# A change to a kernel

A Trainium2 kernel in raw Bass. Each change is traced through the code before it is run; then its result is given, and at the end why.

## The inputs

From the reference program:

~~~python
kernel_name = 'mk_gnn_resnorm_d1_gnn_r8_35aaa1'
_drawn_inputs = setup_inputs
def setup_inputs(seed: int=0):
    np.random.seed(seed)
    _w = jnp.asarray
    def _rec_inputs():
        import jax
        import jax.numpy as jnp
        _gk = jax.random.key(seed)
        x = -0.0005121 + 1.001 * jax.random.normal(jax.random.fold_in(_gk, 1), (6250, 64), jnp.float32)
        src = jax.random.randint(jax.random.fold_in(_gk, 2), (200000,), 0, 6250, jnp.int32)
        dst = jax.random.randint(jax.random.fold_in(_gk, 3), (200000,), 0, 6250, jnp.int32)
        _o = jnp.argsort(dst, stable=True)
        src = src[_o]
        dst = dst[_o]
        edge_attr_64 = -9.77346e-05 + 0.999888 * jax.random.normal(jax.random.fold_in(_gk, 12), (200000, 64), jnp.float32)
        return (x, src, dst, edge_attr_64)
    x, src, dst, edge_attr_64 = _rec_inputs()
    def _L0_gnn_setup():
        import jax, jax.numpy as jnp
        import numpy as np
        N_NODES = 6250
        N_EDGES = 100000
        D_EDGE = 64
        D_NODE = 64
        D_IN = 2 * D_EDGE + D_NODE
        D_HID = 256
        D_OUT = 64
        key = jax.random.key(seed)
        ks = jax.random.split(key, 6)
        node_feat = jax.random.normal(ks[0], (N_NODES, D_NODE), dtype=jnp.float32)
        edge_feat = jax.random.normal(ks[1], (N_EDGES, D_EDGE), dtype=jnp.float32)
        senders = jax.random.randint(ks[2], (N_EDGES,), 0, N_NODES, dtype=jnp.int32)
        receivers = jax.random.randint(ks[3], (N_EDGES,), 0, N_NODES, dtype=jnp.int32)
        W1 = jax.random.normal(ks[4], (D_IN, D_HID), dtype=jnp.float32) * (1.0 / np.sqrt(D_IN))
        b1 = jnp.zeros((D_HID,), dtype=jnp.float32)
        W2 = jax.random.normal(ks[5], (D_HID, D_OUT), dtype=jnp.float32) * (1.0 / np.sqrt(D_HID))
        b2 = jnp.zeros((D_OUT,), dtype=jnp.float32)
        return {'node_feat': node_feat, 'edge_feat': edge_feat, 'senders': senders, 'receivers': receivers, 'W1': W1, 'b1': b1, 'W2': W2, 'b2': b2}
    _L0_gnn_all = _L0_gnn_setup()
    _L0_gnn_in = {k: v for k, v in _L0_gnn_all.items() if k in ('W1', 'b1', 'W2', 'b2')}
    del _L0_gnn_all
    return {'x': x, 'src': src, 'dst': dst, 'edge_attr_64': edge_attr_64, 'L0_gnn_W1': _L0_gnn_in['W1'], 'L0_gnn_b1': _L0_gnn_in['b1'], 'L0_gnn_W2': _L0_gnn_in['W2'], 'L0_gnn_b2': _L0_gnn_in['b2']}
def setup_inputs(seed=0):
    import zlib
    import numpy as np
    out = dict(_drawn_inputs(seed))
    spreads = {'L0_gnn_b1': (0.0, 0.355), 'L0_gnn_b2': (0.0, 0.281)}
    factors = {}
    for name, (base, spread) in spreads.items():
        noise = np.random.default_rng([zlib.crc32(name.encode()), seed]).standard_normal(out[name].shape)
        drawn = base * np.exp(spread * noise) if base else spread * noise
        out[name] = jnp.asarray(drawn.astype(out[name].dtype))
    for name, factor in factors.items():
        out[name] = (out[name] * factor).astype(out[name].dtype)
    return out
~~~

## The kernel

This version passes the check below. Parts that the changes do not touch are left out, as marked.

~~~python
from contextlib import ExitStack
import concourse.bass as bass
from concourse import mybir
from concourse.alu_op_type import AluOpType as ALU
N_NODES = 6250
N_EDGES = 200000
D = 64
D_HID = 256
P = 128
EPS = 1e-05
COLS = 16
QUAD = 4
QUADS = COLS // QUAD
CHUNK = P * COLS
N_CHUNKS = -(-N_EDGES // CHUNK)
LAST_EDGES = N_EDGES - (N_CHUNKS - 1) * CHUNK
LAST_PARTS = LAST_EDGES // COLS
PAD = CHUNK - LAST_EDGES
PAIRS = N_CHUNKS // 2
assert N_CHUNKS % 2 == 0 and LAST_EDGES % COLS == 0 and PAD <= LAST_EDGES
OUT_TABLES = 4
TABLE_ROWS = 6400
SPARE = N_NODES
ZERO_TIMES = 5
assert TABLE_ROWS >= N_NODES + P and TABLE_ROWS % P == 0
NT = N_NODES // P
N_TILES = NT + 1
REST = N_NODES - NT * P
GT = 4
assert NT % (2 * GT) == 0
SHARE = 5
SHARE_FROM = COLS - SHARE
GROUP_BLOCKS = 7
GROUP_NODES = GROUP_BLOCKS * P
NODE_GROUPS = -(-N_NODES // GROUP_NODES)
UNITS = 4
SHARE_CHUNKS = N_CHUNKS - 2 - NODE_GROUPS * UNITS
SHARE_PAIRS = SHARE_CHUNKS // 2
UNIT_TILES = SHARE_CHUNKS // UNITS
SLOT_W = 3 * D + 2
OH_BUFS = 6
assert SHARE_CHUNKS % 2 == 0 and SHARE_CHUNKS % UNITS == 0
assert NODE_GROUPS * GROUP_NODES <= TABLE_ROWS
ALL_TABLES = OUT_TABLES + 1
CODE = 0x3000
POW = 60
def build(nc, x, src, dst, edges, w1, b1, w2, b2, consts, out):
    fp32 = mybir.dt.float32
    bf16 = mybir.dt.bfloat16
    i32 = mybir.dt.int32
    i16 = mybir.dt.int16
    ACT = mybir.ActivationFunctionType
    AX = mybir.AxisListType
    fp16 = mybir.dt.float16
    out_tab = nc.dram_tensor("out_tables", (ALL_TABLES * TABLE_ROWS, D), fp32, kind="Internal").ap()
    slot_tab = nc.dram_tensor("slot_tiles", (NODE_GROUPS, P, SHARE_CHUNKS * SLOT_W), bf16, kind="Internal").ap()
    in_tab = nc.dram_tensor("in_table", (TABLE_ROWS, D), fp32, kind="Internal").ap()
    with ExitStack() as ctx:
        def sb(name, shape, dt=fp32):
            return ctx.enter_context(nc.sbuf_tensor(name, shape, dt))
        def ps(name, shape):
            return ctx.enter_context(nc.psum_tensor(name, shape, fp32))
        def sem(name):
            return ctx.enter_context(nc.semaphore(name))
        cst = sb("cst", [P, 3 * P + 3 + GROUP_NODES + 2 * NODE_GROUPS + 1])
        ident = cst[:, 0:P]
        iota = cst[:, P:2 * P]
        weight = cst[:, 2 * P:2 * P + 1]
        unweight = cst[:, 2 * P + 1:2 * P + 2]
        part_no = cst[:, 2 * P + 2:2 * P + 3]
        above = cst[:, 2 * P + 3:3 * P + 3]
        iota_group = cst[:, 3 * P + 3:3 * P + 3 + GROUP_NODES]
        group_first = cst[:, 3 * P + 3 + GROUP_NODES:3 * P + 3 + GROUP_NODES + NODE_GROUPS + 1]
        group_slot = cst[:, 3 * P + 4 + GROUP_NODES + NODE_GROUPS:3 * P + 4 + GROUP_NODES + 2 * NODE_GROUPS]
        iota_h = sb("iota_h", [P, GROUP_NODES], fp16)
        above_bf = sb("above_bf", [P, P], bf16)
        nothing = sb("nothing", [P, 6 * D], bf16)
        ones_bf = sb("ones_bf", [P, P], bf16)
        slot = sb("slot", [P, SHARE_CHUNKS + 1, SHARE])
        share_nodes = sb("share_nodes", [P, SHARE_CHUNKS, SHARE, 2], bf16)
        fullest = sb("fullest", [P, 1])
        spare_row = sb("spare_row", [P, 1])
        ident_bf = sb("ident_bf", [P, P], bf16)
        ones = sb("ones", [P, P])
        zeros = sb("zeros", [P, 1, TABLE_ROWS // P // ZERO_TIMES * D])
        rows_i = [None, sb("rows_i1", [N_CHUNKS, CHUNK], i32)]
        rows_code = [sb(f"rows_code{n}", [N_CHUNKS, CHUNK], i16) for n in range(2)]
        cols_code = [sb(f"cols_code{n}", [P, N_CHUNKS, COLS], i16) for n in range(2)]
        cols_f = [sb(f"cols_f{n}", [P, N_CHUNKS, COLS]) for n in range(2)]
        lowest = sb("lowest", [N_CHUNKS, 1])
        highest = sb("highest", [N_CHUNKS, 1])
        wide = sb("wide", [N_CHUNKS, 1])
        diag = sb("diag", [N_CHUNKS, N_CHUNKS])
        base = sb("base", [P, N_CHUNKS])
        off_base = sb("off_base", [P, N_CHUNKS])
        win_at = sb("win_at", [1, 1 + N_CHUNKS], i32)
        shift = sb("shift", [P, 1])
        flag_i = sb("flag_i", [P, 1], i32)
        feat = [sb(f"feat{b}", [P, COLS, D]) for b in range(2)]
        rest = [sb(f"rest{b}", [P, COLS, D]) for b in range(2)]
        parts = [sb(f"parts{b}", [P, COLS, 1 + SLOT_W], bf16) for b in range(2)]
        iota_bf = sb("iota_bf", [P, P], bf16)
        same = [sb(f"same{b}", [P, QUAD, P], bf16) for b in range(2)]
        onehot = [sb(f"onehot{b}", [P, QUAD, P], bf16) for b in range(2)]
        rel = [sb(f"rel{b}", [P, COLS]) for b in range(2)]
        payload = [sb(f"payload{b}", [P, COLS, D]) for b in range(2)]
        weights = [sb(f"weights{b}", [P, COLS]) for b in range(2)]
        win_sum = [sb(f"win_sum{b}", [P, D]) for b in range(2)]
        aggT = sb("aggT", [2 * D, TABLE_ROWS])
        repeated = sb("repeated", [P, COLS])
        target = [sb(f"target{b}", [P, COLS], i32) for b in range(2)]
        with ExitStack() as early:
            def sb_early(name, shape, dt=fp32):
                return early.enter_context(nc.sbuf_tensor(name, shape, dt))
            rows_i[0] = sb_early("rows_i0", [N_CHUNKS, CHUNK], i32)
            rows_f = [sb_early(f"rows_f{n}", [N_CHUNKS, CHUNK]) for n in range(2)]
            from_group = sb_early("from_group", [P, SHARE_CHUNKS, SHARE, NODE_GROUPS + 1], bf16)
            in_group = sb_early("in_group", [P, SHARE_CHUNKS, SHARE, NODE_GROUPS], bf16)
            before = sb_early("before", [P, SHARE_CHUNKS, SHARE + 1, NODE_GROUPS], bf16)
            place = sb_early("place", [P, SHARE_CHUNKS, SHARE, NODE_GROUPS])
            first_slot = sb_early("first_slot", [P, SHARE_CHUNKS, NODE_GROUPS])
            node_i = sb_early("node_i", [P, SHARE_CHUNKS, SHARE], i32)
            node_hi_i = sb_early("node_hi_i", [P, SHARE_CHUNKS, SHARE], i32)
        with ExitStack() as middle:
            def sb_middle(name, shape, dt=fp32):
                return middle.enter_context(nc.sbuf_tensor(name, shape, dt))
            to_slot = [sb_middle(f"to_slot{b}", [P, SHARE, GROUP_NODES], bf16) for b in range(2)]
            slots_out = [sb_middle(f"slots_out{b}", [P, NODE_GROUPS, SLOT_W], bf16) for b in range(2)]
            slots_in = [sb_middle(f"slots_in{b}", [P, UNIT_TILES, SLOT_W], bf16) for b in range(2)]
            to_node = [sb_middle(f"to_node{k}", [P, GROUP_NODES], bf16) for k in range(OH_BUFS)]
            slot_rel = [sb_middle(f"slot_rel{b}", [P, UNIT_TILES]) for b in range(2)]
            group_sum = sb_middle("group_sum", [P, GROUP_BLOCKS, D])
        with ExitStack() as late:
            def sb_late(name, shape, dt=fp32):
                return late.enter_context(nc.sbuf_tensor(name, shape, dt))
            tabs = [sb_late(f"tabs{b}", [P, ALL_TABLES, GT * D]) for b in range(2)]
            xT = [sb_late(f"xT{b}", [D, GT * P]) for b in range(2)]
            y = sb_late("y", [P, GT, D])
            y_sum = sb_late("y_sum", [P, GT, D])
            hid = [sb_late(f"hid{b}", [P, 2, GT * P]) for b in range(2)]
        room = sb("room", [P, 13700])
        w1io = sb("w1io", [P, D_HID])
        w1x = sb("w1x", [D, D_HID])
        w2s = sb("w2s", [P, 2, 2 * D])
        b1s = sb("b1s", [P, 2])
        b2s = sb("b2s", [P, D])
        xs = sb("xs", [P, N_TILES, D])
        bank = [ps(f"bank{n}", [P, 512]) for n in range(8)]
        ps_nodes = bank[0]
        ps_pay = bank[1]
        ps_win = bank[2]
        ps_winT = bank[3][0:D, 0:P]
        ps_share = bank[4:8]
        s_cst = sem("s_cst")
        s_row = [sem(f"s_row{n}") for n in range(2)]
        s_w = sem("s_w")
        s_x = sem("s_x")
        s_xz = sem("s_xz")
        s_one = sem("s_one")
        s_zero = sem("s_zero")
        s_pad = sem("s_pad")
        s_pre = sem("s_pre")
        s_tp = sem("s_tp")
        s_te = sem("s_te")
        s_b = sem("s_b")
        s_f = [sem(f"s_f{n}") for n in range(2)]
        s_codes = sem("s_codes")
        s_feat = [sem(f"s_feat{b}") for b in range(2)]
        s_hi = sem("s_hi")
        s_rest = sem("s_rest")
        s_mid = sem("s_mid")
        s_lo = sem("s_lo")
        s_nodes = sem("s_nodes")
        s_same = sem("s_same")
        s_hot = sem("s_hot")
        s_rel = sem("s_rel")
        s_pay = sem("s_pay")
        s_quad = sem("s_quad")
        s_ev = sem("s_ev")
        s_wsum = sem("s_wsum")
        s_wT = sem("s_wT")
        s_wadd = sem("s_wadd")
        s_rep = sem("s_rep")
        s_tgt = sem("s_tgt")
        s_free = sem("s_free")
        s_tab = [sem(f"s_tab{k}") for k in range(OUT_TABLES)]
        s_in = sem("s_in")
        s_inl = sem("s_inl")
        s_in_ready = sem("s_in_ready")
        s_inT = sem("s_inT")
        s_ranks = sem("s_ranks")
        s_nodes_in = sem("s_nodes_in")
        s_to_slot = sem("s_to_slot")
        s_slot = sem("s_slot")
        s_slot_ev = sem("s_slot_ev")
        s_slot_out = [sem(f"s_slot_out{b}") for b in range(2)]
        s_slot_in = [sem(f"s_slot_in{b}") for b in range(2)]
        s_slot_rel = sem("s_slot_rel")
        s_to_node = sem("s_to_node")
        s_tile = sem("s_tile")
        s_sums = sem("s_sums")
        s_flush = sem("s_flush")
        s_share_out = sem("s_share_out")
        s_tail = sem("s_tail")
        s_ina = sem("s_ina")
        s_agg = sem("s_agg")
        GROUPS = NT // GT
        x_out = [sb(f"x_out{b}", [P, GT, 2 * D]) for b in range(2)]
        stats = sb("stats", [P, GT, 6])
        mv = sb("mv", [P, GT, 2])
        var_eps = sb("var_eps", [P, GT])
        minus_half = sb("minus_half", [P, GT])
        in_now = sb("in_now", [P, D])
        rstd = sb("rstd", [P, GT])
        s_load = [sem(f"s_load{b}") for b in range(2)]
        s_sum = sem("s_sum")
        s_xg = sem("s_xg")
        s_nt = sem("s_nt")
        s_cat = sem("s_cat")
        s_h = sem("s_h")
        s_relu = sem("s_relu")
        s_o = sem("s_o")
        s_y = sem("s_y")
        s_yb = sem("s_yb")
        s_st = sem("s_st")
        s_ag = sem("s_ag")
        s_mv = sem("s_mv")
        s_rs = sem("s_rs")
        s_ln = sem("s_ln")
        s_out = sem("s_out")
        PRE_FLAG = 25
        W_LOADS = 5
        block = ctx.enter_context(nc.Block())
        class Mode:
            def __init__(self, n, cols=COLS, window=False, share=False, sums=False, only=0):
                self.n, self.cols, self.window, self.share, self.sums, self.only = n, cols, window, share, sums, only
                self.quads = [(QUAD * q, min(QUAD, cols - QUAD * q)) for q in range(-(-cols // QUAD))]
        SHARING = Mode(0, SHARE_FROM, window=True, share=True)
        SUMMING = Mode(0, window=True, sums=True)
        PLAIN = Mode(0, window=True)
        BY_DST = Mode(1)
        SHARE_BY_SRC = Mode(0, only=SHARE_FROM)
        SHARE_QUADS = len(SHARING.quads)
        assert SHARE_QUADS % 2 == 1
        def quad_no(c, mode):
            return SHARE_QUADS * c if mode is SHARING else QUADS * c - (QUADS - SHARE_QUADS) * SHARE_CHUNKS
        def quad_buf(q, b, mode):
            return (b + q) % 2 if mode is SHARING else q % 2
        def main_loop(e, pair, before_group=None, after_group=None):
            with e.Fori(0, SHARE_PAIRS) as i:
                pair(i, SHARING, None)
            with e.Fori(0, NODE_GROUPS) as g:
                if before_group:
                    before_group(g)
                with e.Fori(0, UNITS // 2) as k:
                    pair(g * (UNITS // 2) + k + SHARE_PAIRS, SUMMING, (g, k))
                if after_group:
                    after_group(g)
            pair(PAIRS - 1, PLAIN, None)
        row_view = [v[0:(N_CHUNKS - 1) * CHUNK].rearrange("(c k) -> c k", k=CHUNK) for v in (src, dst)]
        ROUNDS = -(-NODE_GROUPS // 2)
        SLOT_PARTS = [(0, 6), (6, 12), (12, UNIT_TILES)]
        PRE_RANKS = 20
        def unit_tiles(q):
            return range(UNIT_TILES * q // QUADS, UNIT_TILES * (q + 1) // QUADS)
        TB = 5
        TBATCH = [(n, a, min(a + TB, COLS)) for n in range(2) for a in range(0, COLS, TB)]
        BATCHES = len(TBATCH) // 2
        def tiles_of(t, g, lead=0):
            if isinstance(g, int) and g == GROUPS:
                return t[lead + NT * P:lead + (NT + 1) * P, :]
            return t[bass.ds(g * (GT * P) + lead, GT * P), :].rearrange("(p t) d -> p (t d)", t=GT)
        def tiles_in(g):
            return 1 if isinstance(g, int) and g == GROUPS else GT
        def tile_cols(t, g, n):
            return t[:, bass.ds(g * GT, n), :]
        def all_groups(e, group):
            with e.Fori(0, GROUPS // 2 - 2) as j:
                for b in range(2):
                    group(j, 2 * j + b, b)
            for g in range(GROUPS - 4, GROUPS + 1):
                group(g // 2, g, g % 2)
        @block.sync
        def _(e):
            for n, v in enumerate((src, dst)):
                full = (N_CHUNKS - 1) // 16 * 16
                e.dma_start(rows_i[n][0:full, :], row_view[n][0:full, :]).then_inc(s_row[n], 16)
                e.dma_start(rows_i[n][full:N_CHUNKS - 1, :], row_view[n][full:, :]).then_inc(s_row[n], 16)
                last = v[(N_CHUNKS - 1) * CHUNK:N_EDGES].rearrange("(a k) -> a k", a=1)
                e.dma_start(rows_i[n][N_CHUNKS - 1:N_CHUNKS, 0:LAST_EDGES], last).then_inc(s_row[n], 16)
                e.dma_start(rows_i[n][N_CHUNKS - 1:N_CHUNKS, LAST_EDGES:CHUNK],
                            last[:, LAST_EDGES - PAD:LAST_EDGES]).then_inc(s_row[n], 16)
            def load_chunks(pair, first_chunk, last_pair):
                for b in range(2):
                    c = first_chunk + b
                    e.wait_ge(s_rest, c + 1)
                    if last_pair and b == 1:
                        e.wait_ge(s_pad, 1 if first_chunk == N_CHUNKS - 2 else 2)
                        at, parts_of = (N_CHUNKS - 1) * CHUNK, ((0, P // 2), (P // 2, LAST_PARTS))
                    else:
                        at, parts_of = (2 * pair + b) * CHUNK, ((0, P // 2), (P // 2, P))
                    for lo, hi in parts_of:
                        e.dma_start(feat[b][lo:hi, :, :],
# ... lines 304 to 321 left out
            with e.Fori(0, SHARE_PAIRS) as i:
                load_pair(i, SHARING, None)
            with e.Fori(0, NODE_GROUPS) as g:
                with e.Fori(0, UNITS // 2) as k:
                    load_pair(g * (UNITS // 2) + k + SHARE_PAIRS, SUMMING, (g, k))
# ... lines 327 to 338 left out
            def load_group(g, b):
                n = tiles_in(g)
                for k in range(ALL_TABLES):
                    e.dma_start(tabs[b][:, k, 0:n * D], tiles_of(out_tab, g, k * TABLE_ROWS)).then_inc(s_load[b], 16)
            def group(j, g, b):
                if not isinstance(g, int) or g + 2 <= GROUPS:
                    e.wait_ge(s_sum, g + 1)
                    load_group(g + 2, b)
            e.wait_ge(s_agg, 1)
            e.wait_ge(s_share_out, 16 * (NODE_GROUPS + 1))
            e.wait_ge(s_tail, 3)
            load_group(0, 0)
# ... lines 351 to 358 left out
            def clear(table, s):
                e.dma_start(table.rearrange("(p t r) d -> p t (r d)", p=P, t=ZERO_TIMES),
                            zeros[:, :, :].to_broadcast([P, ZERO_TIMES, zeros.shape[2]])).then_inc(s, 16)
# ... lines 362 to 364 left out
            def uses(k, cols):
                return len(range(k, cols, OUT_TABLES))
# ... lines 367 to 390 left out
            def add_pair(i, mode, at):
                for b in range(2):
                    add_chunk(2 * i + b, b, mode)
# ... lines 394 to 407 left out
            def group(j, g, b):
                e.wait_ge(s_ag, g + 1)
                e.nop(nofuse=True)
                e.tensor_tensor(rstd[:, 0:tiles_in(g)], var_eps[:, 0:tiles_in(g)], minus_half[:, 0:tiles_in(g)],
                                ALU.pow).then_inc(s_rs, 1)
                e.wait_ge(s_ln, g + 1)
                if isinstance(g, int) and g == GROUPS:
                    e.dma_start(out[NT * P:N_NODES, :], xs[0:REST, NT, :]).then_inc(s_out, 16)
                else:
                    e.dma_start(tiles_of(out, g), tile_cols(xs, g, GT).rearrange("p r d -> p (r d)")).then_inc(s_out, 16)
# ... lines 418 to 420 left out
        def _(e):
# ... lines 422 to 442 left out
            def split_hi(i, c, b):
                e.wait_ge(s_feat[b], 32 * (i + 1))
                e.wait_ge(s_quad, QUADS * c + 1)
                e.activation(parts[b][:, :, 1:1 + D], feat[b][:, :, :], ACT.Copy).then_inc(s_hi, 1)
            def split_mid(c, b):
                e.wait_ge(s_rest, c + 3)
                e.activation(parts[b][:, :, 1 + D:1 + 2 * D], rest[b][:, :, :], ACT.Copy).then_inc(s_mid, 1)
            def slots(i, c, b, mode, rounds):
                for r in rounds if mode.share else []:
                    if r == 0:
                        e.wait_ge(s_slot_out[b], 32 * (i + 1))
                    e.wait_ge(s_slot, ROUNDS * c + r + 1)
                    n = min(2, NODE_GROUPS - 2 * r)
                    e.activation(slots_out[b][:, 2 * r:2 * r + n, :],
                                 ps_share[r % 2][:, 0:n * SLOT_W].rearrange("p (g w) -> p g w", w=SLOT_W),
                                 ACT.Copy).then_inc(s_slot_ev, 1)
            def chunk(i, c, b, mode, ahead):
                if ahead:
                    split_hi(i + b, c + 1, 1 - b)
                if mode.share:
                    e.activation(parts[b][:, SHARE_FROM:COLS, 1 + 3 * D:1 + SLOT_W],
                                 share_nodes[:, bass.ds(c, 1), :, :].rearrange("p a k w -> p (a k) w"),
                                 ACT.Copy).then_inc(s_nodes_in, 1)
                for q, (t, n) in enumerate(mode.quads):
                    if q < 2:
                        e.wait_ge(s_free, 2 * c + 1 + q)
                    e.wait_ge(s_pay, quad_no(c, mode) + q + 1)
                    quad = ps_pay[:, 0:n * (D + 1)].rearrange("p (t d) -> p t d", d=D + 1)
                    e.activation(payload[b][:, t:t + n, :], quad[:, :, 1:D + 1], ACT.Copy)
                    e.activation(weights[b][:, t:t + n], quad[:, :, 0], ACT.Copy).then_inc(s_ev, 1)
                    if ahead and q == 0:
                        split_mid(c + 1, 1 - b)
                    slots(i, c, b, mode, [q])
                slots(i, c, b, mode, range(len(mode.quads), ROUNDS))
                if mode.share:
                    for lo, hi in ((0, NODE_GROUPS // 2 + 1), (NODE_GROUPS // 2 + 1, NODE_GROUPS)):
                        e.wait_ge(s_slot_ev, ROUNDS * c + -(-hi // 2) + 2)
                        e.dma_start(slot_tab[lo:hi, :, bass.ds(c * SLOT_W, SLOT_W)].rearrange("g p w -> p g w"),
                                    slots_out[b][:, lo:hi, :]).then_inc(s_slot_out[b], 16)
            def chunk_pair(i, mode, at):
                for b in range(2):
                    chunk(i, 2 * i + b, b, mode, mode is not PLAIN or b == 0)
            def store_group(g):
                e.wait_ge(s_flush, g + 2)
                e.dma_start(out_tab[bass.ds(g * GROUP_NODES + OUT_TABLES * TABLE_ROWS, GROUP_NODES), :].rearrange(
                    "(a p) d -> p a d", p=P), group_sum[:, :, :]).then_inc(s_share_out, 16)
            def prologue(pair):
                split_hi(pair, 2 * pair, 0)
                split_mid(2 * pair, 0)
            prologue(0)
            main_loop(e, chunk_pair, after_group=store_group)
            e.wait_ge(s_pre, PRE_FLAG)
            again = e.value_load(flag_i[0:1, 0:1], min_val=0, max_val=1)
            with e.If(again > 0):
                prologue(PAIRS)
                with e.Fori(PAIRS, 2 * PAIRS - 1) as i:
                    chunk_pair(i, BY_DST, None)
                for b in range(2):
                    chunk(2 * PAIRS - 1, 4 * PAIRS - 2 + b, b, BY_DST, b == 0)
                prologue(2 * PAIRS)
                with e.Fori(2 * PAIRS, 2 * PAIRS + SHARE_PAIRS - 1) as i:
                    chunk_pair(i, SHARE_BY_SRC, None)
                for b in range(2):
                    chunk(2 * PAIRS + SHARE_PAIRS - 1, 2 * (2 * PAIRS + SHARE_PAIRS - 1) + b, b, SHARE_BY_SRC, b == 0)
            e.sem_inc(s_tail, 1)
            def out_of_transposes(g, b):
                n = tiles_in(g) * P
                e.wait_ge(s_nt, g + 1)
                e.activation(aggT[D:2 * D, bass.ds(g * (GT * P), n)], bank[b][D:2 * D, 0:n], ACT.Copy)
                e.activation(xT[b][:, 0:n], bank[b][0:D, 0:n], ACT.Copy).then_inc(s_cat, 1)
            def group(j, g, b):
                n = tiles_in(g) * P
                e.wait_ge(s_o, g + 1)
                for m in range(2):
                    e.wait_ge(s_h, 2 * g + m + 1)
                    e.activation(hid[b][:, m, 0:n], bank[4 + m][:, 0:n], ACT.Relu,
                                 bias=b1s[:, m:m + 1]).then_inc(s_relu, 1)
                if not isinstance(g, int) or g < GROUPS:
                    out_of_transposes(g + 1, 1 - b)
            e.wait_ge(s_w, 16 * W_LOADS)
            out_of_transposes(0, 0)
            all_groups(e, group)
        @block.vector
        def _(e):
            steps = [0]
            def step(ins):
                steps[0] += 1
                ins.then_inc(s_pre, 1)
                e.wait_ge(s_pre, steps[0])
            e.memset(zeros[:, :, :], 0.0).then_inc(s_zero, 1)
            e.memset(ones[:, :], 1.0).then_inc(s_one, 1)
            e.memset(xs[96:P, NT, :], 0.0).then_inc(s_xz, 1)
            e.memset(minus_half[:, :], -0.5)
            e.memset(w2s[:, :, D:2 * D], 0.0)
            step(e.memset(win_at[:, :], 0))
            for s, first in ((s_wsum, 1), (s_wadd, 1), (s_rest, 2), (s_y, 2), (s_o, 2), (s_quad, QUADS + 1),
                             (s_tile, 2 * UNIT_TILES + 1), (s_slot_ev, 2), (s_flush, 1), (s_share_out, 16),
                             (s_slot_out[0], 32), (s_slot_out[1], 32)):
                e.sem_inc(s, first)
            e.wait_ge(s_row[0], 64)
            step(e.tensor_scalar(rows_code[0][:, :], rows_i[0][:, :], CODE, None, ALU.add))
            e.wait_ge(s_cst, 16)
            e.tensor_copy(ident_bf[:, :], ident).then_inc(s_one, 1)
            e.tensor_copy(iota_bf[:, :], iota)
            e.tensor_copy(iota_h[:, :], iota_group)
            e.tensor_copy(above_bf[:, :], above)
            e.memset(ones_bf[:, :], 1.0)
            e.memset(slot[:, SHARE_CHUNKS, :], -1.0)
            e.memset(nothing[:, :], 0.0)
            e.memset(before[:, :, 0, :], 0.0).then_inc(s_one, 1)
            for b in range(2):
                e.tensor_copy(parts[b][:, :, 0], weight.to_broadcast([P, COLS])).then_inc(s_one, 1)
            e.tensor_scalar(spare_row[:, :], part_no, float(SPARE), None, ALU.add).then_inc(s_one, 1)
            e.wait_ge(s_row[1], 64)
            step(e.tensor_reduce(lowest[:, :], rows_i[1][:, :], AX.X, ALU.min))
            step(e.tensor_reduce(highest[:, :], rows_i[1][:, :], AX.X, ALU.max))
            step(e.tensor_tensor(wide[:, :], highest[:, :], lowest[:, :], ALU.subtract))
            step(e.tensor_scalar(wide[:, :], wide[:, :], P - 0.5, None, ALU.is_gt))
            step(e.tensor_scalar(diag[:, :], ident[0:N_CHUNKS, 0:N_CHUNKS], lowest[:, 0:1], None, ALU.mult))
            e.wait_ge(s_b, 1)
            step(e.tensor_copy(base[:, :], bank[4][:, 0:N_CHUNKS]))
            step(e.tensor_copy(win_at[:, 1:], bank[4][0:1, 0:N_CHUNKS]))
            step(e.tensor_scalar(shift[:, :], bank[5][:, 0:1], 0.5, None, ALU.is_gt))
            e.wait_ge(s_te, BATCHES)
            e.wait_ge(s_one, 6)
            step(e.tensor_scalar(cols_code[0][:, :, :], cols_f[0][:, :, :], float(CODE), None, ALU.add))
            share = cols_f[0][:, 0:SHARE_CHUNKS, SHARE_FROM:COLS]
            whole = [P, SHARE_CHUNKS * SHARE]
            step(e.tensor_copy(node_i[:, :, :], share))
            step(e.tensor_scalar(node_hi_i[:, :, :], node_i[:, :, :], 0x1F80, None, ALU.bitwise_and))
            e.tensor_copy(share_nodes[:, :, :, 0], node_hi_i[:, :, :])
            e.tensor_tensor(share_nodes[:, :, :, 1], node_i[:, :, :], node_hi_i[:, :, :], ALU.subtract)
            for k in range(SHARE):
                last = e.tensor_tensor(
                    from_group[:, :, k, :],
                    cols_f[0][:, 0:SHARE_CHUNKS, SHARE_FROM + k:SHARE_FROM + k + 1].to_broadcast(
                        [P, SHARE_CHUNKS, NODE_GROUPS + 1]),
                    group_first.rearrange("p (a g) -> p a g", a=1).to_broadcast([P, SHARE_CHUNKS, NODE_GROUPS + 1]),
                    ALU.is_ge)
            step(last)
            step(e.tensor_tensor(in_group[:, :, :, :].rearrange("p c k g -> p (c k) g"),
                                 from_group[:, :, :, 0:NODE_GROUPS].rearrange("p c k g -> p (c k) g"),
                                 from_group[:, :, :, 1:].rearrange("p c k g -> p (c k) g"), ALU.subtract))
            for k in range(SHARE):
                step(e.tensor_tensor(before[:, :, k + 1, :], before[:, :, k, :], in_group[:, :, k, :], ALU.add))
            e.wait_ge(s_ranks, 1)
            ranks = bank[6][:, 0:SHARE_CHUNKS * NODE_GROUPS].rearrange("p (c g) -> p c g", g=NODE_GROUPS)
            step(e.tensor_tensor(first_slot[:, :, :], ranks, group_slot.rearrange("p (a g) -> p a g", a=1).to_broadcast(
                [P, SHARE_CHUNKS, NODE_GROUPS]), ALU.add))
            step(e.tensor_reduce(fullest[:, :], bank[7][:, 0:SHARE_CHUNKS * NODE_GROUPS], AX.X, ALU.max))
            step(e.tensor_scalar(fullest[:, :], fullest[:, :], P + 0.5, None, ALU.is_gt))
            step(e.tensor_tensor(shift[:, :], shift[:, :], fullest[:, :], ALU.max))
            step(e.tensor_copy(flag_i[:, :], shift[:, :]))
            assert steps[0] == PRE_FLAG, steps
            step(e.tensor_scalar(shift[:, :], shift[:, :], float(1 << 14), None, ALU.mult))
            for k in range(SHARE):
                last = e.tensor_tensor(place[:, :, k, :], before[:, :, k, :], first_slot[:, :, :], ALU.add)
            step(last)
            step(e.tensor_tensor(place[:, :, :, :].rearrange("p c k g -> p (c k g)"),
                                 place[:, :, :, :].rearrange("p c k g -> p (c k g)"),
                                 in_group[:, :, :, :].rearrange("p c k g -> p (c k g)"), ALU.mult))
            step(e.tensor_reduce(slot[:, 0:SHARE_CHUNKS, :].rearrange("p c k -> p (c k)"),
                                 place[:, :, :, :].rearrange("p c k g -> p (c k) g"), AX.X, ALU.add))
            step(e.tensor_scalar(slot[:, :, :], slot[:, :, :], shift[:, 0:1], None, ALU.subtract))
            step(e.tensor_scalar(off_base[:, :], base[:, :], shift[:, 0:1], None, ALU.subtract))
            e.wait_ge(s_te, 2 * BATCHES)
            e.wait_ge(s_one, 6)
            def split_rest(c, b):
                e.wait_ge(s_hi, c + 1)
                e.tensor_tensor(rest[b][:, :, :], feat[b][:, :, :], parts[b][:, :, 1:1 + D],
                                ALU.subtract).then_inc(s_rest, 1)
            def split_lo(c, b):
                e.wait_ge(s_mid, c + 1)
                e.tensor_tensor(parts[b][:, :, 1 + 2 * D:1 + 3 * D], rest[b][:, :, :],
                                parts[b][:, :, 1 + D:1 + 2 * D], ALU.subtract).then_inc(s_lo, 1)
            def add_window(c, b, d):
                at = e.value_load(win_at[0:1, bass.ds(d, 1)], min_val=0, max_val=N_NODES)
                e.wait_ge(s_wT, c + 1)
                e.wait_ge(s_wadd, c + 2)
                e.tensor_tensor(aggT[0:D, bass.ds(at, P)], aggT[0:D, bass.ds(at, P)], ps_winT,
                                ALU.add).then_inc(s_wadd, 1)
            def to_slots(c, b, columns):
                for k in columns:
                    last = e.tensor_scalar(to_slot[b][:, k, :], iota_h[:, :],
                                           slot[:, bass.ds(c, 1), k:k + 1].rearrange("p a k -> p (a k)"),
                                           None, ALU.is_equal)
                if SHARE - 1 in columns:
                    last.then_inc(s_to_slot, 1)
            def tiles_to_nodes(u, b, tiles):
                for i in tiles:
                    last_user = i - OH_BUFS
                    if last_user < 0:
                        last_user = max(range(i, UNIT_TILES, OH_BUFS)) - UNIT_TILES
                    e.wait_ge(s_tile, UNIT_TILES * u + last_user + 2 + 2 * UNIT_TILES)
                    e.nop(nofuse=True)
                    e.tensor_scalar(to_node[i % OH_BUFS][:, :], iota_h[:, :], slot_rel[b][:, i:i + 1], None,
                                    ALU.is_equal).then_inc(s_to_node, 1)
            def read_window(c, b):
                e.wait_ge(s_quad, QUADS * c + 5)
                e.tensor_reduce(win_sum[1 - b][:, :], ps_win[:, 0:3 * D].rearrange("p (k d) -> p d k", k=3),
                                AX.X, ALU.add).then_inc(s_wsum, 1)
            def chunk(c, b, d, mode, ahead, group, u):
                if mode.window:
                    e.wait_ge(s_quad, QUADS * c + 1)
                    e.tensor_scalar(rel[b][:, :], cols_f[1][:, bass.ds(d, 1), :].rearrange("p a j -> p (a j)"),
                                    off_base[:, bass.ds(d, 1)], None, ALU.subtract).then_inc(s_rel, 1)
                for q in range(QUADS):
                    e.wait_ge(s_quad, QUADS * c + q + 4)
                    if q < len(mode.quads):
                        t, n = mode.quads[q]
                        e.wait_ge(s_nodes, quad_no(c, mode) + q + 1)
                        own = cols_code[mode.n][:, bass.ds(d, 1), t:t + n].bitcast(bf16).rearrange(
                            "p a (j k) -> p (a j) k", k=1).to_broadcast([P, n, P])
                        e.tensor_tensor(same[quad_buf(q, b, mode)][:, 0:n, :],
                                        ps_nodes[:, 0:n * P].rearrange("p (j k) -> p j k", k=P),
                                        own, ALU.is_equal).then_inc(s_same, 1)
                    if mode.window:
                        if q == 0:
                            e.wait_ge(s_rel, c + 1)
                        for j in range(QUAD):
                            hot = e.tensor_scalar(onehot[q % 2][:, j, :], iota_bf[:, :],
                                                  rel[b][:, QUAD * q + j:QUAD * q + j + 1], None, ALU.is_equal)
                        hot.then_inc(s_hot, 1)
                        if q == 0:
                            read_window(c, b)
                    if mode.share and q > 0:
                        to_slots(c + 1, 1 - b, range(2 * q - 2, min(2 * q, SHARE)))
                    if mode.sums:
                        if q == 0:
                            e.wait_ge(s_slot_in[b], group[1])
                            e.nop(nofuse=True)
                            e.scalar_tensor_tensor(slot_rel[b][:, :], slots_in[b][:, :, 3 * D],
                                                   group_first[:, bass.ds(group[0], 1)], slots_in[b][:, :, 3 * D + 1],
                                                   ALU.subtract, ALU.add).then_inc(s_slot_rel, 1)
                            e.wait_ge(s_slot_rel, u + 1)
                        tiles_to_nodes(u, b, unit_tiles(q))
                    if ahead and q == 0:
                        split_rest(c + 1, 1 - b)
                    if mode.window and q == 1:
                        add_window(c, b, d)
                    if ahead and q == 2:
                        split_lo(c + 1, 1 - b)
                e.wait_ge(s_ev, quad_no(c, mode) + len(mode.quads) + 2)
                e.wait_ge(s_free, 2 * c + 2)
                n = mode.cols
                e.tensor_scalar(repeated[:, 0:n], weights[b][:, 0:n], unweight, 2.5, ALU.mult, ALU.is_ge).then_inc(s_rep, 1)
                e.wait_ge(s_rep, c + 1)
                first = mode.only
                ins = e.scalar_tensor_tensor(target[b][:, first:n], repeated[:, first:n], spare_row[:, 0:1],
                                             cols_f[mode.n][:, bass.ds(d, 1), first:n].rearrange("p a j -> p (a j)"),
                                             ALU.mult, ALU.max)
                if first:
                    ins = e.tensor_copy(target[b][:, 0:first], spare_row[:, 0:1].to_broadcast([P, first]))
                ins.then_inc(s_tgt, 1)
            def pad(c):
                e.wait_ge(s_rest, c + 1)
                e.memset(feat[1][64:P, :, :], 0.0).then_inc(s_pad, 1)
            def chunk_pair(i, mode, at, less=0):
                if mode is PLAIN:
                    pad(2 * i + 1)
                for b in range(2):
                    g, k = at or (0, 0)
                    chunk(2 * i + b, b, 2 * i + b - less, mode, mode is not PLAIN or b == 0,
                          at and (g, (UNITS // 2 * g + k + 1) * 16 * len(SLOT_PARTS)), UNITS * g + 2 * k + b)
            def flush(g):
                e.wait_ge(s_sums, g + 1)
                e.wait_ge(s_share_out, 16 * (g + 1))
                for k in range(4):
                    n = min(2, GROUP_BLOCKS - 2 * k)
                    last = e.tensor_reduce(group_sum[:, 2 * k:2 * k + n, :],
                                           ps_share[k][:, 0:n * 3 * D].rearrange("p (a k d) -> p a d k", k=3, d=D),
                                           AX.X, ALU.add)
                last.then_inc(s_flush, 1)
            def prologue(c):
                split_rest(c, 0)
                split_lo(c, 0)
            prologue(0)
            to_slots(0, 0, range(SHARE))
            main_loop(e, chunk_pair, after_group=flush)
            read_window(N_CHUNKS, 0)
            add_window(N_CHUNKS, 0, N_CHUNKS)
            again = e.value_load(flag_i[0:1, 0:1], min_val=0, max_val=1)
            with e.If(again > 0):
                e.tensor_scalar(rows_code[1][:, :], rows_i[1][:, :], CODE, None, ALU.add).then_inc(s_codes, 1)
                e.tensor_scalar(cols_code[1][:, :, :], cols_f[1][:, :, :], float(CODE), None, ALU.add).then_inc(s_codes, 1)
                e.wait_ge(s_codes, 2)
                prologue(2 * PAIRS)
                with e.Fori(PAIRS, 2 * PAIRS - 1) as i:
                    chunk_pair(i, BY_DST, None, N_CHUNKS)
                pad(4 * PAIRS - 1)
                for b in range(2):
                    chunk(4 * PAIRS - 2 + b, b, N_CHUNKS - 2 + b, BY_DST, b == 0, None, 0)
                prologue(4 * PAIRS)
                with e.Fori(2 * PAIRS, 2 * PAIRS + SHARE_PAIRS - 1) as i:
                    chunk_pair(i, SHARE_BY_SRC, None, 2 * N_CHUNKS)
                for b in range(2):
                    c = 2 * (2 * PAIRS + SHARE_PAIRS - 1) + b
                    chunk(c, b, c - 2 * N_CHUNKS, SHARE_BY_SRC, b == 0, None, 0)
                e.wait_ge(s_wadd, N_CHUNKS + 3)
                with e.Fori(0, N_TILES) as i:
                    e.wait_ge(s_inT, i + 1)
# ... lines 744 to 749 left out
            def sum_tables(j, g, b):
                n = tiles_in(g)
                e.tensor_copy(x_out[b][:, 0:n, 0:D], tile_cols(xs, g, n)).then_inc(s_xg, 1)
                e.wait_ge(s_load[b], 16 * ALL_TABLES * (j + 1))
                e.tensor_reduce(x_out[b][:, 0:n, D:2 * D],
                                tabs[b][:, :, 0:n * D].rearrange("p k (r d) -> p r d k", d=D),
                                AX.X, ALU.add).then_inc(s_sum, 1)
# ... lines 757 to 793 left out
        def _(e):
# ... lines 795 to 809 left out
            e.wait_ge(s_pre, PRE_RANKS)
            counts = before[:, :, SHARE, :]
            e.matmul(bank[6][:, 0:SHARE_CHUNKS * NODE_GROUPS], above_bf[:, :], counts, start=True, stop=True)
            e.matmul(bank[7][:, 0:SHARE_CHUNKS * NODE_GROUPS], ones_bf[:, :], counts, start=True, stop=True).then_inc(s_ranks, 1)
            e.wait_ge(s_te, 2 * BATCHES)
            e.wait_ge(s_pre, PRE_FLAG)
            def window_to_columns(c, b):
                e.wait_ge(s_wsum, c + 2)
                e.wait_ge(s_wadd, c + 2)
                e.nop(nofuse=True)
                e.transpose(ps_winT, win_sum[1 - b][:, :], ident).then_inc(s_wT, 1)
            def spread(d, q, n):
                row = ident_bf[0:N_CHUNKS, bass.ds(d, 1)].to_broadcast([N_CHUNKS, P])
                v = rows_code[n][:, :].bitcast(bf16).rearrange("c (p q j) -> c q j p", q=QUADS, j=QUAD)
                e.matmul(ps_nodes[:, :], row, v[:, q, :, :], start=True, stop=True).then_inc(s_nodes, 1)
            def slot_round(c, b, r):
                e.wait_ge(s_slot_ev, ROUNDS * c + r + 1)
                if r == 0:
                    e.wait_ge(s_to_slot, c + 1)
                    e.wait_ge(s_nodes_in, c + 1)
                for g in range(2 * r, min(2 * r + 2, NODE_GROUPS)):
                    o = g % 2 * SLOT_W
                    for k in range(SHARE):
                        last = e.matmul(ps_share[r % 2][:, o:o + SLOT_W], to_slot[b][:, k, g * P:(g + 1) * P],
                                        parts[b][:, SHARE_FROM + k, 1:], start=(k == 0), stop=(k == SHARE - 1))
                last.then_inc(s_slot, 1)
            def sum_tile(u, b, i):
                e.wait_ge(s_to_node, UNIT_TILES * u + i + 1)
                for a in range(GROUP_BLOCKS):
                    last = e.matmul(ps_share[a // 2][:, a % 2 * 3 * D:(a % 2 + 1) * 3 * D],
                                    to_node[i % OH_BUFS][:, a * P:(a + 1) * P], slots_in[b][:, i, 0:3 * D],
                                    start=False, stop=False)
                last.then_inc(s_tile, 1)
            def zero_sums(g):
                e.wait_ge(s_flush, g + 1)
                e.wait_ge(s_slot_ev, ROUNDS * SHARE_CHUNKS + 2)
                for k in range(4):
                    e.matmul(ps_share[k][:, 0:6 * D], nothing[:, 0:P], nothing[:, :], start=True, stop=False)
            def end_sums(g):
                for k in range(4):
                    last = e.matmul(ps_share[k][:, 0:6 * D], nothing[:, 0:P], nothing[:, :], start=False, stop=True)
                last.then_inc(s_sums, 1)
# ... lines 852 to 889 left out
            def chunk_pair(i, mode, at, less=0):
                g, k = at or (0, 0)
                for b in range(2):
                    chunk(2 * i + b, b, 2 * i + b - less, mode, UNITS * g + 2 * k + b, mode is not PLAIN or b == 0)
# ... lines 894 to 910 left out
            def transposes(g, b):
                e.wait_ge(s_sum, g + 1)
                e.wait_ge(s_xg, g + 1)
                n = tiles_in(g)
                for t in range(n):
                    last = e.transpose(bank[b][:, t:n * P:n], x_out[b][:, t, :], ident)
                last.then_inc(s_nt, 1)
            def hidden(g, b):
                n = tiles_in(g)
                e.wait_ge(s_cat, g + 1)
                for m in range(2):
                    if not isinstance(g, int) or g > 0:
                        e.wait_ge(s_relu, 2 * g + m - 1)
                    h = bank[4 + m][:, 0:n * P]
                    e.matmul(h, w1io[:, m * P:(m + 1) * P], aggT[:, bass.ds(g * (GT * P), n * P)],
                             start=True, stop=False)
                    e.matmul(h, w1x[:, m * P:(m + 1) * P], xT[b][:, 0:n * P], start=False, stop=True).then_inc(s_h, 1)
# ... lines 928 to 947 left out
def kernel(x, src, dst, edge_attr_64, L0_gnn_W1, L0_gnn_b1, L0_gnn_W2, L0_gnn_b2):
# ... lines 949 to 952 left out
    consts = np.concatenate([np.eye(P, dtype=np.float32), np.tile(part.T, (P, 1)),
                             np.exp2(POW - part), np.exp2(part - POW), part, (part < part.T),
                             np.tile(np.arange(GROUP_NODES), (P, 1)),
                             np.tile(np.arange(NODE_GROUPS + 1) * GROUP_NODES, (P, 1)),
                             np.tile(np.arange(NODE_GROUPS) * P, (P, 1))], axis=1).astype(np.float32)
# ... lines 958 to 961 left out
    args = [nc.dram_tensor(k, v.shape, mybir.dt.from_np(v.dtype), kind="ExternalInput").ap()
            for k, v in arrays.items()]
    out = nc.dram_tensor("out", (N_NODES, D), mybir.dt.float32, kind="ExternalOutput").ap()
# ... lines 965 to 968 left out
~~~

## The check

Each version is built for the chip and then run in the instruction-level simulator with its race detector on. The run must end, and the outputs must be finite and agree with the reference within bounds. A version can fail by a data race, a semaphore race, a deadlock, NaN or inf, wrong values, a read of memory that it has not written, or a refusal by the build. The simulator fills memory that was never written with NaN and refuses most reads of bytes that still belong to an earlier tile. The race detector takes semaphore waits and drains, with what follows from them, as order. Queue order serves between TensorE's matmuls and transposes, except in the row-tile case below; on another engine it does not order a compute instruction's write after an earlier compute instruction's read, whatever the distance. It also counts as data races, when nothing orders them, two engines on one PSUM bank and 32-partition quadrant, reads included; two matmuls from different row tiles of one tiling mode into one bank and quadrant; and two Pool instructions in which different Q7 cores both read or both write the same 16 partitions, the cores being counted from each operand's start partition. A wait on an engine's compute instruction covers its earlier compute instructions. Most reads of SBUF or PSUM bytes last written under another tensor's name are refused, padding included.

## Change 1, to the kernel above

~~~diff
--- before.py
+++ after.py
@@ -30,6 +30,7 @@
 assert NT % (2 * GT) == 0
 SHARE = 5
 SHARE_FROM = COLS - SHARE
+SLOTS = P
 GROUP_BLOCKS = 7
 GROUP_NODES = GROUP_BLOCKS * P
 NODE_GROUPS = -(-N_NODES // GROUP_NODES)
@@ -138,7 +139,10 @@
             y = sb_late("y", [P, GT, D])
             y_sum = sb_late("y_sum", [P, GT, D])
             hid = [sb_late(f"hid{b}", [P, 2, GT * P]) for b in range(2)]
-        room = sb("room", [P, 13700])
+        share_edges = SHARE_CHUNKS * SHARE
+        sb("room", [P, 3 * CHUNK + share_edges * (NODE_GROUPS + 1) // 2 + share_edges * NODE_GROUPS // 2
+                    + SHARE_CHUNKS * (SHARE + 1) * NODE_GROUPS // 2 + share_edges * NODE_GROUPS
+                    + SHARE_CHUNKS * NODE_GROUPS + 2 * share_edges + 2 * P])
         w1io = sb("w1io", [P, D_HID])
         w1x = sb("w1x", [D, D_HID])
         w2s = sb("w2s", [P, 2, 2 * D])
@@ -590,7 +594,7 @@
             step(e.tensor_tensor(first_slot[:, :, :], ranks, group_slot.rearrange("p (a g) -> p a g", a=1).to_broadcast(
                 [P, SHARE_CHUNKS, NODE_GROUPS]), ALU.add))
             step(e.tensor_reduce(fullest[:, :], bank[7][:, 0:SHARE_CHUNKS * NODE_GROUPS], AX.X, ALU.max))
-            step(e.tensor_scalar(fullest[:, :], fullest[:, :], P + 0.5, None, ALU.is_gt))
+            step(e.tensor_scalar(fullest[:, :], fullest[:, :], SLOTS + 0.5, None, ALU.is_gt))
             step(e.tensor_tensor(shift[:, :], shift[:, :], fullest[:, :], ALU.max))
             step(e.tensor_copy(flag_i[:, :], shift[:, :]))
             assert steps[0] == PRE_FLAG, steps
~~~

### Trace

1. The hunks, in order.
   - Hunk 1 adds the module constant `SLOTS = P`. It touches no buffer.
   - Hunk 2 adds the Python integer `share_edges` and replaces `room = sb("room", [P, 13700])` by an unbound `sb("room", [P, ...])` whose width is a formula. It can move `w1io`, `w1x`, `w2s`, `b1s`, `b2s`, `xs`, `x_out`, `stats` and the other later tensors.
   - Hunk 3 changes the threshold for `fullest` from `P + 0.5` to `SLOTS + 0.5`. No semaphore, bank or index changes.

2. Constants by hand: N_CHUNKS = 98, NODE_GROUPS = ceil(6250/896) = 7, SHARE_CHUNKS = 98 - 2 - 28 = 68, UNIT_TILES = 17, SLOT_W = 194. `SLOTS` follows `P = 128` in the file, so it is defined, and no printed name collides with it (`slots` and `SLOT_PARTS` differ).

3. The width of room: share_edges = 68*5 = 340. The terms are 6144, 340*8//2 = 1360, 340*7//2 = 1190, 68*6*7//2 = 1428, 340*7 = 2380, 68*7 = 476, 2*340 = 680 and 2*128 = 256. The running sum is 7504, 8694, 10122, 12502, 12978, 13658, 13914 words. `//` binds with `*` left to right, so each bf16 term is halved after its full product, and all are even. The room is 55656 bytes against 54800 before, 856 more.

4. Does room still cover the early scope? That scope holds `rows_i0` and two `rows_f` (24576 bytes), `from_group` 5440, `in_group` 4760, `before` 5712, `place` 9520, `first_slot` 1904, and `node_i` with `node_hi_i` 2720: 54632 in all. If each tensor were padded to 32 bytes, about 88 more would be needed. 55656 covers both figures, so `w1io`, loaded at the start, does not land on `node_hi_i`.

5. Middle scope: `to_slot` 17920, `slots_out` 5432, `slots_in` 13192, `to_node` 10752, `slot_rel` 136, `group_sum` 1792, giving 49224. Late scope: `tabs` 10240, `xT` 4096, `y` and `y_sum` 2048, `hid` 8192, giving 24576. Both lie inside room, starting at the same address as before. Their overlaps with early tensors, and the waits that order them, are unaltered, since nothing in front of the scopes changed size.

6. Does SBUF still hold everything? Bytes per partition ahead of room:
   - `cst` to `zeros`: 14340.
   - `rows_i1`, `rows_code`, `cols_code`, `cols_f`: 35200, reaching 49540.
   - `lowest` to `flag_i`: 1592, reaching 51132.
   - `feat`, `rest`, `parts`: 28864, reaching 79996.
   - `iota_bf`, `same`, `onehot`, `rel`, `payload`, `weights`, `win_sum`: 13312, reaching 93308.
   - `aggT`, `repeated`, `target`: 25792, reaching 119100.

   Room brings 174756. The weights and `b1s`, `b2s` add 3336, `xs` 12544, `x_out` 4096 and the small statistics tensors 432, for 195164. The Trainium skill, on SBUF, gives about 208 KiB usable. Some 17700 remain, far more than padding of about seventy tensors could use.

7. Could the moved tensors be misaligned? Room grows by 856 bytes, a multiple of 4, and every moved tensor is fp32. The SBUF page of the Trainium skill asks only for a start at a multiple of the element size. Ports and perf modes do not turn on this shift in a way that alters values.

8. Is the unbound tensor released early? `sb` returns `ctx.enter_context(...)`, and `ctx` holds the allocation until its block ends, so dropping the Python name frees nothing. Printed lines never use `room` as a variable; whether left-out lines do cannot be seen, but its only role in print is reserving space. Nothing reads its bytes under that name, so no unwritten read arises.

9. The threshold: `SLOTS + 0.5` is 128.5, the same immediate as before. The step count is the same number of `step(...)` calls, so `assert steps[0] == PRE_FLAG` still sees 25 and `s_pre` waits of 20 and 25 keep their meaning. `flag_i` takes the same value, and both branches are as before.

10. Order: no wait, increment, queue or bank is added or removed. Each engine's neighbours are the same instructions. The left-out parts of add_chunk, chunk, group, kernel, load_chunks and load_pair are not touched by the diff.

11. Weighing: the riskiest point is the region behind the scoped tensors, where too small a room would let persistent weights share bytes with early work. The formula gives 13914 words against a need of 13658, and the total stays well under the limit. The immediate is unchanged. The forecast is that the version builds and gives the same results as before.

Verdict before the run: it passes the check (chance of passing: 97 in 100).

### Result

The version passed the check.

## Why change 1 passed

A near version failed with a data race:

~~~text
RaceCondition: Single-core race (core 0)
WRITE(node_hi_i) without proper synchronization with prior op WRITE(w1io) that updates s_w to 16, but this WRITE only waited on s_w >= 0. The prior op is SDMA packets on HWDGE queue of Activation (qActDynamicHW) engines 0,1,2,3,4,5,6,7,8,9,10,11,12,13,14,15 (#1 on engine 0).
Prior Instruction I-1962 : ACT DMACopy out=[dt.float32@w1io_set:[[256, 128], [1, 256]]] in=[dt.float32@in_w1_set:[[256, 128], [1, 256]]] queue=qActDynamicHW mode=Copy oob_is_err=True cce_op=AluOpType.bypass single_packet=False ant_dge_precooked=True  update:S[s_w]+=16
[cut]
~~~

From that version to this one:

~~~diff
--- before.py
+++ after.py
@@ -143,5 +143,5 @@
         sb("room", [P, 3 * CHUNK + share_edges * (NODE_GROUPS + 1) // 2 + share_edges * NODE_GROUPS // 2
                     + SHARE_CHUNKS * (SHARE + 1) * NODE_GROUPS // 2 + share_edges * NODE_GROUPS
-                    + SHARE_CHUNKS * NODE_GROUPS + 2 * share_edges])
+                    + SHARE_CHUNKS * NODE_GROUPS + 2 * share_edges + 2 * P])
         w1io = sb("w1io", [P, D_HID])
         w1x = sb("w1x", [D, D_HID])
~~~

The early scope ends in front of `room`, so its tensors and `room` start at one address. `w1io`, filled by an Activation-queue DMA counted on `s_w`, lies directly behind `room`. The version holds only if `room` reaches past the end of `node_hi_i`, the last early tensor, which the Vector engine writes with no wait on `s_w`.

The near version's width was 13658 words, 54632 bytes, exactly the bare sum of the early tensors. Its run reports `WRITE(node_hi_i)` against the earlier `WRITE(w1io)`, with the wait standing at `s_w >= 0`. So the allocator places the tensors further apart than their bare sizes, likely by padding. With 32-byte padding, `node_hi_i` would end 72 bytes past that sum, while a padded `room` would end 24 bytes past it. The printed code does not show the padding rule.

The term `+ 2 * P` adds 256 words, 1024 bytes, giving 55656 bytes, and `w1io` moves clear. The old literal 13700, 54800 bytes, was 168 bytes above the bare sum, 96 past the end of `node_hi_i` if padding is 32 bytes, and also sufficed. The deciding rule, that shared bytes written by a DMA and an engine need an order between the two writes, from semaphore waits or drains and what follows from them, follows from the check's text and is shown by the message. `SLOTS + 0.5` remains 128.5.

On a chip. No chip run of this version is shown, and a pass in the simulator leaves that open.

The trace in hindsight. The forecast was right. Step 4 decided it: bare sum 54632, about 88 bytes of possible padding, and 55656 covering both. Its figures recount correctly, as do the totals of steps 3, 5 and 6. Step 11 is false in "13914 words against a need of 13658": a room of exactly 13658 words raced in the near run, so the need is larger; `node_hi_i` ends at 13676 words if padding is 32 bytes. The pass settles the doubts about the total space, the unbound name and the shifted tensors in the simulator. Step 8 left open whether unseen lines use `room`; the passing run answers that.

To carry over. When a reserving tensor's size is rewritten as a sum of the tensors that overlay it, add the allocator's padding for each of them and check which tensor lies directly behind, who writes it and on which semaphore.
